# A change to a kernel

A Trainium2 kernel in raw Bass. Each change is traced through the code before it is run; then its result is given, and at the end why.

## The kernel

This version passes the check below. Parts that the changes do not touch are left out, as marked.

~~~python
from contextlib import ExitStack
import concourse.bass as bass
from concourse import mybir
ALU = mybir.AluOpType
ACT = mybir.ActivationFunctionType
AX = mybir.AxisListType
F32 = mybir.dt.float32
F32R = mybir.dt.float32r
EPS = 1e-5
PI = 3.14159265358979
ROUND = 12582912.0
TWO_PI_HI = 6.28125
# ... lines 13 to 15 left out
def audio_tower(nc, x, w_real, w_imag, phases, ln_w, ln_b, in_w, in_b, conv_w, conv_b, xproj_w,
                dtproj_w, dtproj_b, D_param, out_w, out_b, gate_w, gate_b, W1, b1, W2, b2, out):
    B, S, CIN = x.shape
    COUT, _, K = w_real.shape
    SO = S - K + 1
    NL, D, DI2 = in_w.shape
    DI = DI2 // 2
    DS = (xproj_w.shape[2] - dtproj_w.shape[1]) // 2
    RK = dtproj_w.shape[1]
    E, _, H = W1.shape
    G = 4
    NCH = B // G
    UI = S // 2
    U = (SO + 1) // 2
    JT = K // 2 + 1
# ... lines 31 to 36 stand in the diff
    with ExitStack() as ctx:
        def sb(name, shape, dt=F32):
            return ctx.enter_context(nc.sbuf_tensor(name, shape, dt))
        def sem(name):
            return ctx.enter_context(nc.semaphore(name))
        bank = [ctx.enter_context(nc.psum_tensor(f"bank{i}", [128, 512], F32)) for i in range(8)]
        HEAD = bank[0]
        RING = [[bank[1], bank[2]], [bank[3], bank[4]]]
        HID = [bank[5], bank[6]]
        YB = bank[7]
        ident = sb("ident", [128, 128])
# ... lines 48 to 52 left out
        b1c = vcol[:, 6 * NL:6 * NL + E]
# ... lines 54 to 66 left out
        inh = sb("inh", [128, NL, DI2], F32R)
        inl = sb("inl", [128, NL, DI2], F32R)
# ... lines 69 to 76 left out
        owd = sb("owd", [DI, NL, D])
        obr = sb("obr", [U, NL, D])
# ... lines 79 to 82 left out
        rank = sb("rank", [U, E])
        w1f = sb("w1f", [128, E, H])
# ... lines 85 to 91 stand in the diff
        r1m = sb("r1m", [U, NB])
        xs = sb("xs", [UI, G, 128])
# ... lines 94 to 96 left out
        ct = sb("ct", [U, TD])
# ... lines 98 to 110 left out
        base = sb("base", [U, 2, TD])
        base_t = sb("base_t", [U, 2, TD])
        at = [sb(f"at{i}", [128, 2 * HALF], F32R) for i in range(3)]
# ... lines 114 to 136 left out
        lsel = sb("lsel", [U, NB, E])
        lsh = sb("lsh", [U, NB, E])
        lex = sb("lex", [U, NB, E])
# ... lines 140 to 147 stand in the diff
        s_w = sem("weights_in")
        s_id = sem("ident_ready")
        s_pz = sem("pool_consts")
# ... lines 151 to 161 left out
        weights_ready = sem("weights_ready")
        s_x = sem("x_in")
        s_out = sem("out_stored")
        xt_ready = sem("xt_ready")
        xh_ready = sem("xh_ready")
        xl_ready = sem("xl_ready")
        conv_done = sem("conv_done")
        cf_ready = sem("cf_ready")
        t1_done = sem("t1_done")
        c_saved = sem("c_saved")
        ln_sum = [sem(f"ln_sum{i}") for i in range(3)]
        ln_d = [sem(f"ln_d{i}") for i in range(3)]
        ln_sq = [sem(f"ln_sq{i}") for i in range(3)]
        ln_ve = [sem(f"ln_ve{i}") for i in range(3)]
        ln_var = [sem(f"ln_var{i}") for i in range(3)]
        ln_small = [sem(f"ln_small{i}") for i in range(3)]
        ln_a = [sem(f"ln_a{i}") for i in range(3)]
        ln_hi = [sem(f"ln_hi{i}") for i in range(3)]
        ln_lo = [sem(f"ln_lo{i}") for i in range(3)]
        base_part = [sem(f"base_part{i}") for i in range(2)]
        base_ready = [sem(f"base_ready{i}") for i in range(2)]
        t2_done = [sem(f"t2_done{i}") for i in range(3)]
        at_a = [sem(f"at_a{i}") for i in range(3)]
        at_b = [sem(f"at_b{i}") for i in range(3)]
        in_done = [sem(f"in_done{i}") for i in range(2)]
        xc_ready = [sem(f"xc_ready{i}") for i in range(2)]
        sg_ready = [sem(f"sg_ready{i}") for i in range(2)]
        u0_ready = [sem(f"u0_ready{i}") for i in range(2)]
        bc_done = [sem(f"bc_done{i}") for i in range(2)]
        bm_ready = [sem(f"bm_ready{i}") for i in range(2)]
        bcp_ready = [sem(f"bcp_ready{i}") for i in range(2)]
        bc_ready = [sem(f"bc_ready{i}") for i in range(2)]
        dt_done = [sem(f"dt_done{i}") for i in range(2)]
# ... lines 195 to 197 left out
        dt_ready = [sem(f"dt_ready{i}") for i in range(2)]
        u1_ready = [sem(f"u1_ready{i}") for i in range(2)]
        o0_done = [sem(f"o0_done{i}") for i in range(2)]
        o1_done = [sem(f"o1_done{i}") for i in range(2)]
        zy_ready = [sem(f"zy_ready{i}") for i in range(2)]
        zb_ready = [sem(f"zb_ready{i}") for i in range(2)]
        z_ready = [sem(f"z_ready{i}") for i in range(2)]
        gate_done = sem("gate_done")
        lgt_ready = sem("lgt_ready")
        lsh_ready = sem("lsh_ready")
        lex_ready = sem("lex_ready")
        gate_step = sem("gate_step")
        cw_ready = sem("cw_ready")
        cwT_done = sem("cwT_done")
        cwT_ready = sem("cwT_ready")
        b2_done = sem("b2_done")
        acc_init = sem("acc_init")
        hid_done = sem("hid_done")
        gelu_done = sem("gelu_done")
# ... lines 217 to 222 stand in the diff
            (vrow[2 * NL:3 * NL, :], conv_w[:, conv_w.shape[1] - 1, :]),
            (vrow[3 * NL:4 * NL, :], conv_b),
            (vrow[4 * NL:5 * NL, :], dtproj_b),
            (vrow[5 * NL:6 * NL, :], D_param),
            (vrow[6 * NL:6 * NL + E, :], b1),
            (wr_s[:, :], w_real.rearrange("o i k -> o (i k)")),
            (wi_s[:, :], w_imag.rearrange("o i k -> o (i k)")),
            (ph[:, 0, :], phases.rearrange("(a k) -> a k", a=1).broadcast_to([COUT, K])),
# ... lines 231 to 239 left out
        for h in range(2):
            weight_loads.append((vrow[6 * NL + E:7 * NL + E, h * D:(h + 1) * D], ln_w))
            weight_loads.append((vrow[7 * NL + E:8 * NL + E, h * D:(h + 1) * D], ln_b))
            weight_loads.append((inw[h * D:(h + 1) * D, :, :], in_w.rearrange("l d n -> d l n")))
            weight_loads.append((gwf[h * D:(h + 1) * D, :], gate_w))
            weight_loads.append((w1f[h * D:(h + 1) * D, :, :], W1.rearrange("e d h -> d e h")))
        NW = 16 * (len(weight_loads) + NB)
        @block.sync
        def _(sp):
            for dst, src in weight_loads:
# ... lines 250 to 258 stand in the diff
                sp.dma_start(out_pairs[:, bass.ds(c * G, G), :],
# ... lines 260 to 274 stand in the diff
            for e in range(E):
                pool.memset(rank[:, e:e + 1], float(E - e)).then_inc(s_pz, 1)
            pool.memset(ident[:, :], 0.0).then_inc(s_id, 1)
# ... lines 278 to 284 stand in the diff
            def td(a):
                return a.rearrange("u (n d) -> u n d", d=D)
# ... lines 287 to 293 stand in the diff
                pool.wait_ge(ln_small[i], c * n + 1)
                pool.tensor_tensor(r1q[:, :], lnr[:, i, :], lnr[:, i, :], ALU.mult).then_inc(ln_small[i], 1)
                pool.wait_ge(ln_small[i], c * n + 2)
                pool.tensor_tensor(r1v[:, :], r1q[:, :], lnvar[:, i, :], ALU.mult).then_inc(ln_small[i], 1)
                pool.wait_ge(ln_small[i], c * n + 3)
                pool.tensor_tensor(r1m[:, :], r1v[:, :], inv_d[:, :], ALU.mult).then_inc(ln_small[i], 1)
                pool.wait_ge(ln_small[i], c * n + 4)
                pool.tensor_tensor(r1w[:, :], r1m[:, :], eps[:, :], ALU.add).then_inc(ln_small[i], 1)
                pool.wait_ge(ln_small[i], c * n + 5)
                pool.tensor_tensor(r2[:, :], r1w[:, :], nhalf[:, :], ALU.pow).then_inc(ln_small[i], 1)
                pool.wait_ge(ln_small[i], c * n + 6)
# ... lines 305 to 382 stand in the diff
                                   bias=bias_g[:, l:l + 1]).then_inc(sg_ready[l], 1)
# ... lines 384 to 434 stand in the diff
            def link(ins):
                steps[0] += 1
                ins.then_inc(v_w, 1)
                dve.wait_ge(v_w, steps[0])
            dve.wait_ge(s_w, NW)
# ... lines 440 to 486 left out
            dve.nop().then_inc(weights_ready, 1)
            def td(a):
                return a.rearrange("u (n d) -> u n d", d=D)
            def bcast(a, w=D):
# ... lines 491 to 530 stand in the diff
                ln_center(i, c, src)
                ln_variance(i, c)
                ln_scale(i, c)
                ln_split(i, c)
# ... lines 535 to 563 stand in the diff
                    cols = slice(h * HALF, (h + 1) * HALF)
                    dve.wait_ge(ex_ready[l], 2 * c + h + 1)
                    dve.tensor_scalar(ex[l][:, cols], ex[l][:, cols], SOFTPLUS_CAP, None, ALU.min)\
                        .then_inc(exc_ready[l], 1)
            def steps_of_time(l, c):
# ... lines 569 to 575 stand in the diff
                    dve.wait_ge(u0_ready[l], 2 * c + h + 1)
                    dve.tensor_tensor(dt[l][:, cols], dt[l][:, cols], u0[l][:, cols], ALU.mult)\
                        .then_inc(u1_ready[l], 1)
# ... lines 579 to 585 stand in the diff
                dve.tensor_tensor(td(zy[l][:, :]), td(RING[l][1][0:U, :]), bcast(bc[l][:, :]), ALU.mult)\
# ... lines 587 to 597 stand in the diff
                at_step = [0]
                def link(ins):
# ... lines 600 to 604 left out
                ranks = rank[:, :].rearrange("u (a e) -> u a e", a=1).broadcast_to([U, NB, E])
                dve.wait_ge(gate_done, c + 1)
# ... lines 607 to 613 stand in the diff
                link(dve.reduce_max(lkx[:, :], lcd[:, :, :], AX.X))
                link(dve.tensor_tensor(lhot[:, :, :], lcd[:, :, :], spread(lkx), ALU.is_equal))
                link(dve.scalar_tensor_tensor(lg2[:, :, :], lhot[:, :, :], LOGIT_DROP, lgt[:, :, :], ALU.mult, ALU.add))
                link(dve.reduce_max(lmx2[:, :], lg2[:, :, :], AX.X))
                link(dve.tensor_tensor(leq2[:, :, :], lg2[:, :, :], spread(lmx2), ALU.is_equal))
                link(dve.tensor_tensor(lcd2[:, :, :], leq2[:, :, :], ranks, ALU.mult))
                link(dve.reduce_max(lkx2[:, :], lcd2[:, :, :], AX.X))
                link(dve.tensor_tensor(lhot2[:, :, :], lcd2[:, :, :], spread(lkx2), ALU.is_equal))
                dve.tensor_tensor(lsel[:, :, :], lhot[:, :, :], lhot2[:, :, :], ALU.add)
                dve.wait_ge(lex_ready, c + 1)
                link(dve.reduce_sum(lsm[:, :], lex[:, :, :], AX.X))
# ... lines 625 to 661 stand in the diff
            pe.wait_ge(s_w, NW)
            pe.transpose(bank[6][:, 0:NV], vrow[:, :], ident[0:NV, 0:NV]).then_inc(vcol_done, 1)
            pe.wait_ge(vcol_ready, 1)
            for l in range(NL):
                for h in range(2):
                    mm = pe.matmul(bank[3][:, 2 * l + h:2 * l + h + 1], inw[0:D, l, h * DI:(h + 1) * DI],
                                   lnb[0:D, l:l + 1], start=True, stop=True)
            mm.then_inc(inbias_done, 1)
            for l in range(NL):
                mm = pe.transpose(bank[4][0:RK, l * DI:(l + 1) * DI], xpw[:, l, 0:RK], ident[:, :])
            mm.then_inc(xpT_done, 1)
            pe.wait_ge(xpT_ready, 1)
            for l in range(NL):
                mm = pe.matmul(bank[5][:, l * DI:(l + 1) * DI], xpT[:, l, :], dpw[:, l, :], start=True, stop=True)
            mm.then_inc(wdt_done, 1)
            pe.wait_ge(wk_ready, 1)
            for j in range(JT):
                for p in range(2):
                    mm = pe.transpose(bank[j // 4][:, (j % 4) * 128 + p * COUT:(j % 4) * 128 + (p + 1) * COUT],
                                      wk[:, 2 * j + 1 - p:2 * j + 3 - p, :].rearrange("o k i -> o (k i)"),
                                      ident[0:COUT, 0:COUT])
            mm.then_inc(cwp_done, 1)
            pe.wait_ge(weights_ready, 1)
            def cols(n):
# ... lines 686 to 692 stand in the diff
            def conv(c):
                pe.wait_ge(xl_ready, c + 1)
                n = 0
                for w, v in ((cwh, xh), (cwh, xl), (cwl, xh)):
                    for j in range(JT):
                        mm = pe.matmul(HEAD[:, 0:G * U], w[:, j, :], v[:, :, j:j + U],
                                       start=(n == 0), stop=(n == 3 * JT - 1))
                        n += 1
                mm.then_inc(conv_done, 1)
            def transpose_c(c):
                pe.wait_ge(cf_ready, c + 1)
                for g in range(G):
                    mm = pe.transpose(HEAD[0:U, g * 128:(g + 1) * 128], cf[:, g, :], ident[:, :])
                mm.then_inc(t1_done, 1)
            def transpose_rows(i, c, to):
# ... lines 708 to 730 stand in the diff
                    pe.wait_ge(sg_ready[l], 2 * c + h + 1)
                    for n in range(G):
                        mm = pe.matmul(RING[l][h][0:U, n * 128:(n + 1) * 128], xc[l][:, cols(h * G + n)],
                                       xpw[:, l, RK:RK + 2 * DS], start=True, stop=True)
                    mm.then_inc(bc_done[l], 1)
            def project_dt(l, c):
                for h in range(2):
# ... lines 738 to 750 stand in the diff
                                   start=True, stop=True)
                mm.then_inc(o1_done[l], 1)
# ... lines 753 to 769 stand in the diff
            def hidden(e, c):
                for h in range(2):
                    if e:
                        pe.wait_ge(gelu_done, 2 * E * c + 2 * e + h - 1)
                    for k, w in enumerate((w1h, w1l)):
                        mm = pe.matmul(HID[h][:, 0:HALF], w[:, e, :], at[2][:, h * HALF:(h + 1) * HALF],
                                       start=(k == 0), stop=(k == 1))
                    mm.then_inc(hid_done, 1)
            def expert_out(e, c):
                if e:
                    pe.wait_ge(py_ready, E * c + e)
                else:
                    pe.wait_ge(acc_init, c + 1)
                pe.wait_ge(gelu_done, 2 * E * c + 2 * e + 2)
                for n in range(NB):
# ... lines 785 to 808 stand in the diff
        'L0_ffn_gate_b', 'L0_ffn_W1', 'L0_ffn_b1', 'L0_ffn_W2', 'L0_ffn_b2']
# ... lines 810 to 828 left out
~~~

## The check

Each version is built for the chip and then run in the instruction-level simulator with its race detector on. The run must end, and the outputs must be finite and agree with the reference within bounds. A version can fail by a data race, a semaphore race, a deadlock, NaN or inf, wrong values, a read of memory that it has not written, or a refusal by the build. The simulator fills memory that was never written with NaN and refuses most reads of bytes that still belong to an earlier tile.

## Change 1, to the kernel above

~~~diff
--- before.py
+++ after.py
@@ -31,6 +31,7 @@
     NB = 2 * G
     HALF = NB // 2 * U
     TD = NB * D
+    EP = 128 // NB
     xv = x.rearrange("b (v c) i -> v b (c i)", c=2)
     out_pairs = out[:, 0:2 * (U - 1), :].rearrange("b (u c) d -> u b (c d)", c=2)
     out_last = out[:, 2 * (U - 1):SO, :].rearrange("b c d -> c b d")
@@ -85,7 +86,7 @@
         w1h = sb("w1h", [128, E, H], F32R)
         w1l = sb("w1l", [128, E, H], F32R)
         w2s = sb("w2s", [H, E, D])
-        b2d = sb("b2d", [NB * E, NB, D])
+        b2d = sb("b2d", [128, NB, D])
         nhalf = sb("nhalf", [U, NB])
         inv_d = sb("inv_d", [U, NB])
         eps = sb("eps", [U, NB])
@@ -140,8 +141,8 @@
         lsm = sb("lsm", [U, NB])
         lrc = sb("lrc", [U, NB])
         lpw = sb("lpw", [U, NB, E])
-        cwt = sb("cwt", [U, NB, E])
-        cwT = sb("cwT", [NB * E, U])
+        cwt = sb("cwt", [U, NB, EP])
+        cwT = sb("cwT", [128, U])
         gl = [sb(f"gl{i}", [H, 2 * HALF]) for i in range(2)]
         py = [sb(f"py{i}", [U, TD]) for i in range(2)]
         acc = sb("acc", [U, TD])
@@ -217,6 +218,16 @@
         y_done = sem("y_done")
         py_ready = sem("py_ready")
         acc_add = sem("acc_add")
+        def reuse(eng, last, n):
+            if not isinstance(n, int) or n > 0:
+                eng.wait_ge(last, n)
+        def run_steps(eng, step, peeled=0):
+            for t in range(4):
+                step(t, *(t - k if t >= k else None for k in (1, 2, 3)))
+            with eng.Fori(1, NCH - 3 - peeled) as i:
+                step(i + 3, i + 2, i + 1, i)
+            for t in range(NCH - peeled, NCH + 3):
+                step(*(t - k if t - k < NCH else None for k in range(4)))
         block = ctx.enter_context(nc.Block())
         weight_loads = [
             (vrow[0:2 * NL, :], in_b.rearrange("l (h d) -> (l h) d", h=2)),
@@ -250,9 +261,9 @@
                 sp.dma_start(dst, src).then_inc(s_w, 16)
             sp.wait_ge(s_pz, 1)
             for n in range(NB):
-                sp.dma_start(b2d[n * E:(n + 1) * E, n, :], b2).then_inc(s_w, 16)
+                sp.dma_start(b2d[n * EP:n * EP + E, n, :], b2).then_inc(s_w, 16)
             def load(c):
-                sp.wait_ge(xt_ready, c)
+                reuse(sp, xt_ready, c)
                 sp.dma_start(xs[:, :, :], xv[:, bass.ds(c * G, G), :]).then_inc(s_x, 16)
             def store(c):
                 sp.wait_ge(acc_add, (c + 1) * E)
@@ -260,15 +271,18 @@
                              acc[0:U - 1, :].rearrange("u (g n) -> u g n", g=G)).then_inc(s_out, 16)
                 sp.dma_start(out_last[:, bass.ds(c * G, G), :],
                              acc[U - 1:U, :].rearrange("u (g n) -> u g n", g=G)[:, :, 0:D]).then_inc(s_out, 16)
+            def step(h, a, b, f):
+                if h is not None and not (isinstance(h, int) and h == NCH - 1):
+                    load(h + 1)
+                if f is not None:
+                    store(f)
             load(0)
-            with sp.Fori(0, NCH - 1) as c:
-                load(c + 1)
-                store(c)
-            store(NCH - 1)
+            run_steps(sp, step, peeled=1)
             sp.wait_ge(s_out, 32 * NCH)
         @block.gpsimd
         def _(pool):
             pool.memset(b2d[:, :, :], 0.0).then_inc(s_pz, 1)
+            pool.memset(cwt[:, :, :], 0.0).then_inc(s_pz, 1)
             pool.memset(nhalf[:, :], -0.5).then_inc(s_pz, 1)
             pool.memset(inv_d[:, :], 1.0 / D).then_inc(s_pz, 1)
             pool.memset(eps[:, :], EPS).then_inc(s_pz, 1)
@@ -278,7 +292,7 @@
             pool.wait_ge(s_id, 1)
             pool.affine_select(out=ident[:, :], in_=ident[:, :], compare_op=ALU.not_equal, fill=1.0,
                                base=0, pattern=[[-1, 128]], channel_multiplier=1).then_inc(s_id, 1)
-            pool.wait_ge(s_pz, 4 + E)
+            pool.wait_ge(s_pz, 5 + E)
             pool.wait_ge(s_w, NW)
             def bcast(a):
                 return a.rearrange("u (n a) -> u n a", a=1).broadcast_to([U, NB, D])
@@ -287,7 +301,7 @@
             def ln_rows(i, c):
                 n = 1 if i else 7
                 pool.wait_ge(ln_ve[i], c + 1)
-                pool.wait_ge(ln_a[i], c)
+                reuse(pool, ln_a[i], c)
                 pool.tensor_tensor(lnr[:, i, :], lnve[:, i, :], nhalf[:, :], ALU.pow).then_inc(ln_small[i], 1)
                 if i:
                     return
@@ -305,78 +319,99 @@
                 pool.tensor_tensor(r12[:, :], r2[:, :], lnr[:, i, :], ALU.mult).then_inc(ln_small[i], 1)
             def ln_split(i, c):
                 pool.wait_ge(ln_small[i], (c + 1) * (1 if i else 7))
-                pool.wait_ge(t2_done[i], 2 * c)
-                pool.wait_ge(ln_lo[i], c)
+                reuse(pool, t2_done[i], 2 * c)
+                reuse(pool, ln_lo[i], c)
                 pool.tensor_tensor(lhl[:, i, :, 0:D].bitcast(F32R), td(lnd[:, i, :]),
                                    bcast(lnr[:, i, :] if i else r12[:, :]), ALU.mult).then_inc(ln_hi[i], 1)
             def base0(c):
-                pool.wait_ge(zy_ready[0], c)
-                pool.wait_ge(z_ready[0], c)
+                pool.wait_ge(ln_small[0], c * 7 + 1)
+                reuse(pool, base_ready[0], c)
                 pool.tensor_tensor(td(base_t[:, 0, :]), td(lnd[:, 0, :]), bcast(lnr[:, 0, :]), ALU.mult)\
                     .then_inc(base_part[0], 1)
                 pool.wait_ge(base_part[0], c + 1)
+                reuse(pool, zb_ready[0], c)
                 pool.tensor_tensor(td(base[:, 0, :]), td(base_t[:, 0, :]),
                                    obr[:, 0:1, :].broadcast_to([U, NB, D]), ALU.add).then_inc(base_ready[0], 1)
+            def base1_part(c):
+                pool.wait_ge(c_saved, c + 1)
+                reuse(pool, base_ready[1], c)
+                pool.tensor_tensor(td(base_t[:, 1, :]), td(ct[:, :]), obr[:, 1:2, :].broadcast_to([U, NB, D]),
+                                   ALU.add).then_inc(base_part[1], 1)
             def base1(c):
+                pool.wait_ge(base_part[1], c + 1)
                 pool.wait_ge(z_ready[0], c + 1)
-                pool.wait_ge(z_ready[1], c)
-                pool.tensor_tensor(base_t[:, 1, :], z[0][:, :], ct[:, :], ALU.add).then_inc(base_part[1], 1)
-                pool.wait_ge(base_part[1], c + 1)
-                pool.tensor_tensor(td(base[:, 1, :]), td(base_t[:, 1, :]),
-                                   obr[:, 1:2, :].broadcast_to([U, NB, D]), ALU.add).then_inc(base_ready[1], 1)
-            def experts(c):
-                for e in range(E):
-                    pool.wait_ge(py_ready, c * E + e + 1)
-                    if e == 0:
-                        pool.wait_ge(acc_init, c + 1)
-                    pool.wait_ge(acc_add, c * E + e)
-                    pool.tensor_tensor(acc[:, :], acc[:, :], py[e % 2][:, :], ALU.add).then_inc(acc_add, 1)
-            with pool.Fori(0, NCH) as c:
-                ln_rows(0, c)
-                base0(c)
-                ln_split(0, c)
-                ln_rows(1, c)
-                ln_split(1, c)
-                base1(c)
-                ln_rows(2, c)
-                ln_split(2, c)
-                experts(c)
+                reuse(pool, zb_ready[1], c)
+                pool.tensor_tensor(base[:, 1, :], base_t[:, 1, :], z[0][:, :], ALU.add).then_inc(base_ready[1], 1)
+            def add_expert(e, c):
+                pool.wait_ge(py_ready, c * E + e + 1)
+                if e == 0:
+                    pool.wait_ge(acc_init, c + 1)
+                reuse(pool, acc_add, c * E + e)
+                pool.tensor_tensor(acc[:, :], acc[:, :], py[e % 2][:, :], ALU.add).then_inc(acc_add, 1)
+            def step(h, a, b, f):
+                if a is not None:
+                    base1_part(a)
+                if a is not None:
+                    ln_rows(1, a)
+                    ln_split(1, a)
+                if f is not None:
+                    add_expert(0, f)
+                    add_expert(1, f)
+                if h is not None:
+                    ln_rows(0, h)
+                    ln_split(0, h)
+                if f is not None:
+                    add_expert(2, f)
+                    add_expert(3, f)
+                if b is not None:
+                    ln_rows(2, b)
+                    ln_split(2, b)
+                if f is not None:
+                    for e in range(4, E):
+                        add_expert(e, f)
+                if h is not None:
+                    base0(h)
+                if a is not None:
+                    base1(a)
+            run_steps(pool, step)
         @block.scalar
         def _(act):
             act.wait_ge(angles_ready, 1)
             act.activation(cs[:, :, :], phk[:, :, :], ACT.Sin).then_inc(sin_ready, 1)
             def head_hi(c):
                 act.wait_ge(xt_ready, c + 1)
-                act.wait_ge(conv_done, c)
+                reuse(act, conv_done, c)
                 act.copy(xh[:, :, 0:UI], HEAD[:, 0:G * UI].rearrange("p (g v) -> p g v", g=G))\
                     .then_inc(xh_ready, 1)
             def head_conv(c):
                 act.wait_ge(conv_done, c + 1)
-                act.wait_ge(t1_done, c)
+                reuse(act, t1_done, c)
                 act.copy(cf[:, :, :], HEAD[:, 0:G * U].rearrange("p (g u) -> p g u", g=G)).then_inc(cf_ready, 1)
             def head_tok(c):
                 act.wait_ge(t1_done, c + 1)
-                act.wait_ge(base_part[1], c)
+                reuse(act, ln_d[0], c)
+                reuse(act, base_part[1], c)
                 act.copy(ct[:, :], HEAD[0:U, :]).then_inc(c_saved, 1)
             def ln_square(i, c):
                 act.wait_ge(ln_d[i], c + 1)
-                act.wait_ge(ln_var[i], c)
+                reuse(act, ln_var[i], c)
                 act.activation(lnsq[:, i, :], lnd[:, i, :], ACT.Square).then_inc(ln_sq[i], 1)
             def at_second(i, c, src):
                 act.wait_ge(t2_done[i], 2 * c + 2)
                 if i < 2:
-                    act.wait_ge(in_done[i], 4 * c)
+                    reuse(act, in_done[i], 4 * c)
                 else:
-                    act.wait_ge(hid_done, 2 * E * c)
-                    act.wait_ge(gate_done, c)
+                    reuse(act, hid_done, 2 * E * c)
+                    reuse(act, gate_done, c)
                 act.copy(at[i][:, HALF:2 * HALF], src[:, 0:HALF]).then_inc(at_b[i], 1)
-            def silus(l, c):
+            def silu_x(l, c):
                 for h in range(2):
                     act.wait_ge(in_done[l], 4 * c + h + 1)
-                    act.wait_ge(dt_done[l], 2 * c)
-                    act.wait_ge(u0_ready[l], 2 * c)
+                    reuse(act, o0_done[l], c)
+                    reuse(act, u0_ready[l], 2 * c)
                     act.activation(xc[l][:, h * HALF:(h + 1) * HALF], RING[l][h][:, 0:HALF], ACT.Silu,
                                    bias=bias_x[:, l:l + 1], scale=tapw[:, l:l + 1]).then_inc(xc_ready[l], 1)
+            def silu_gate(l, c):
                 for h in range(2):
                     act.wait_ge(in_done[l], 4 * c + h + 3)
                     act.activation(sg[l][:, h * HALF:(h + 1) * HALF], RING[l][h][:, 0:HALF], ACT.Silu,
@@ -384,51 +419,86 @@
             def states(l, c):
                 for h in range(2):
                     act.wait_ge(bc_done[l], 2 * c + h + 1)
-                    act.wait_ge(bcp_ready[l], 2 * c)
+                    reuse(act, bcp_ready[l], 2 * c)
                     act.copy(bm[l][:, h * G:(h + 1) * G, :],
                              RING[l][h][0:U, :].rearrange("u (n s) -> u n s", n=G)[:, :, 0:DS])\
                         .then_inc(bm_ready[l], 1)
-            def softplus(l, c):
+            def softplus_exp(l, c):
                 for h in range(2):
                     act.wait_ge(dt_done[l], 2 * c + h + 1)
-                    act.wait_ge(dt_ready[l], 2 * c)
+                    reuse(act, dt_ready[l], 2 * c)
                     act.activation(ex[l][:, h * HALF:(h + 1) * HALF], RING[l][h][:, 0:HALF], ACT.Exp,
                                    bias=dpb[:, l:l + 1]).then_inc(ex_ready[l], 1)
+            def softplus_ln(l, c):
                 for h in range(2):
                     act.wait_ge(exc_ready[l], 2 * c + h + 1)
                     act.activation(ex[l][:, h * HALF:(h + 1) * HALF], ex[l][:, h * HALF:(h + 1) * HALF],
                                    ACT.Ln, bias=1.0).then_inc(lg_ready[l], 1)
             def gate_exp(c):
                 act.wait_ge(lsh_ready, c + 1)
-                act.wait_ge(cw_ready, c)
+                reuse(act, cw_ready, c)
                 act.activation(lex[:, :, :], lsh[:, :, :], ACT.Exp).then_inc(lex_ready, 1)
-            def gelus(c):
-                for e in range(E):
-                    for h in range(2):
-                        act.wait_ge(hid_done, 2 * E * c + 2 * e + h + 1)
-                        if e >= 2:
-                            act.wait_ge(y_done, E * c + e - 1)
-                        else:
-                            act.wait_ge(y_done, E * c)
-                        act.activation(gl[e % 2][:, h * HALF:(h + 1) * HALF], HID[h][:, 0:HALF], ACT.Gelu,
-                                       bias=b1c[:, e:e + 1]).then_inc(gelu_done, 1)
+            def gelu(e, c):
+                for h in range(2):
+                    act.wait_ge(hid_done, 2 * E * c + 2 * e + h + 1)
+                    if e >= 2:
+                        act.wait_ge(y_done, E * c + e - 1)
+                    else:
+                        reuse(act, y_done, E * c)
+                    act.activation(gl[e % 2][:, h * HALF:(h + 1) * HALF], HID[h][:, 0:HALF], ACT.Gelu,
+                                   bias=b1c[:, e:e + 1]).then_inc(gelu_done, 1)
+            def step(h, a, b, f):
+                if a is not None:
+                    at_second(0, a, RING[0][1])
+                if b is not None:
+                    at_second(1, b, RING[1][1])
+                if a is not None:
+                    silu_x(0, a)
+                if b is not None:
+                    silu_x(1, b)
+                if f is not None:
+                    at_second(2, f, HID[1])
+                if a is not None:
+                    silu_gate(0, a)
+                if b is not None:
+                    silu_gate(1, b)
+                act.preload_act_table_set("natural_log_exp_and_others")
+                if f is not None:
+                    gate_exp(f)
+                if a is not None:
+                    states(0, a)
+                if b is not None:
+                    states(1, b)
+                if h is not None:
+                    head_hi(h)
+                if a is not None:
+                    softplus_exp(0, a)
+                if b is not None:
+                    softplus_exp(1, b)
+                if a is not None:
+                    softplus_ln(0, a)
+                if b is not None:
+                    softplus_ln(1, b)
+                if h is not None:
+                    head_conv(h)
+                    head_tok(h)
+                if f is not None:
+                    gelu(0, f)
+                if a is not None:
+                    ln_square(1, a)
+                if f is not None:
+                    gelu(1, f)
+                if h is not None:
+                    ln_square(0, h)
+                if f is not None:
+                    gelu(2, f)
+                if b is not None:
+                    ln_square(2, b)
+                if f is not None:
+                    for e in range(3, E):
+                        gelu(e, f)
             act.wait_ge(weights_ready, 1)
-            with act.Fori(0, NCH) as c:
-                head_hi(c)
-                head_conv(c)
-                head_tok(c)
-                ln_square(0, c)
-                for l in range(NL):
-                    if l:
-                        ln_square(1, c)
-                    at_second(l, c, RING[l][1])
-                    silus(l, c)
-                    states(l, c)
-                    softplus(l, c)
-                ln_square(2, c)
-                at_second(2, c, HID[1])
-                gate_exp(c)
-                gelus(c)
+            run_steps(act, step)
         @block.vector
         def _(dve):
             steps = [0]
@@ -491,40 +561,40 @@
                 return a.rearrange("u (n a) -> u n a", a=1).broadcast_to([U, NB, w])
             def head_lo(c):
                 dve.wait_ge(xh_ready, c + 1)
-                dve.wait_ge(conv_done, c)
+                reuse(dve, conv_done, c)
                 dve.tensor_tensor(xl[:, :, 0:UI], HEAD[:, 0:G * UI].rearrange("p (g v) -> p g v", g=G),
                                   xh[:, :, 0:UI].bitcast(F32), ALU.subtract).then_inc(xl_ready, 1)
             def ln_center(i, c, src):
                 if i == 0:
                     dve.wait_ge(c_saved, c + 1)
-                    dve.wait_ge(base_part[0], c)
+                    reuse(dve, base_part[0], c)
                 else:
                     dve.wait_ge(z_ready[i - 1], c + 1)
-                dve.wait_ge(ln_d[i], c)
+                reuse(dve, ln_d[i], c)
                 dve.reduce_sum(lnsum[:, i, :], td(src[:, :]), AX.X).then_inc(ln_sum[i], 1)
                 dve.wait_ge(ln_sum[i], c + 1)
-                dve.wait_ge(ln_sq[i], c)
-                dve.wait_ge(ln_a[i], c)
-                dve.wait_ge(ln_hi[i], c)
+                reuse(dve, ln_sq[i], c)
+                reuse(dve, ln_a[i], c)
+                reuse(dve, ln_hi[i], c)
                 dve.scalar_tensor_tensor(td(lnd[:, i, :]), bcast(lnsum[:, i, :]), -1.0 / D, td(src[:, :]),
                                          ALU.mult, ALU.add).then_inc(ln_d[i], 1)
             def ln_variance(i, c):
                 dve.wait_ge(ln_sq[i], c + 1)
-                dve.wait_ge(ln_small[i], c * (1 if i else 7))
-                dve.wait_ge(ln_ve[i], c)
+                reuse(dve, ln_small[i], c * (1 if i else 7))
+                reuse(dve, ln_ve[i], c)
                 dve.reduce_sum(lnvar[:, i, :], td(lnsq[:, i, :]), AX.X).then_inc(ln_var[i], 1)
                 dve.wait_ge(ln_var[i], c + 1)
                 dve.tensor_scalar(lnve[:, i, :], lnvar[:, i, :], 1.0 / D, EPS, ALU.mult, ALU.add)\
                     .then_inc(ln_ve[i], 1)
             def ln_scale(i, c):
                 dve.wait_ge(ln_small[i], (c + 1) * (1 if i else 7))
-                dve.wait_ge(ln_lo[i], c)
+                reuse(dve, ln_lo[i], c)
                 dve.tensor_tensor(td(lna[:, i, :]), td(lnd[:, i, :]), bcast(lnr[:, i, :] if i else r12[:, :]),
                                   ALU.mult).then_inc(ln_a[i], 1)
             def ln_split(i, c):
                 dve.wait_ge(ln_hi[i], c + 1)
                 dve.wait_ge(ln_a[i], c + 1)
-                dve.wait_ge(t2_done[i], 2 * c)
+                reuse(dve, t2_done[i], 2 * c)
                 dve.tensor_tensor(lhl[:, i, :, D:2 * D], td(lna[:, i, :]), lhl[:, i, :, 0:D],
                                   ALU.subtract).then_inc(ln_lo[i], 1)
             def layernorm(i, c, src):
@@ -535,29 +605,29 @@
             def at_first(i, c, src):
                 dve.wait_ge(t2_done[i], 2 * c + 1)
                 if i < 2:
-                    dve.wait_ge(in_done[i], 4 * c)
+                    reuse(dve, in_done[i], 4 * c)
                 else:
-                    dve.wait_ge(hid_done, 2 * E * c)
-                    dve.wait_ge(gate_done, c)
+                    reuse(dve, hid_done, 2 * E * c)
+                    reuse(dve, gate_done, c)
                 dve.tensor_copy(at[i][:, 0:HALF], src[:, 0:HALF]).then_inc(at_a[i], 1)
             def gated(l, c):
                 for h in range(2):
                     cols = slice(h * HALF, (h + 1) * HALF)
                     dve.wait_ge(xc_ready[l], 2 * c + h + 1)
                     dve.wait_ge(sg_ready[l], 2 * c + h + 1)
-                    dve.wait_ge(o0_done[l], c)
-                    dve.wait_ge(u1_ready[l], 2 * c)
+                    reuse(dve, o0_done[l], c)
+                    reuse(dve, u1_ready[l], 2 * c)
                     dve.tensor_tensor(u0[l][:, cols], xc[l][:, cols], sg[l][:, cols], ALU.mult)\
                         .then_inc(u0_ready[l], 1)
             def states(l, c):
                 for h in range(2):
                     dve.wait_ge(bm_ready[l], 2 * c + h + 1)
-                    dve.wait_ge(bc_ready[l], c)
+                    reuse(dve, bc_ready[l], c)
                     dve.tensor_tensor(bcp[l][:, h * G:(h + 1) * G, :],
                                       RING[l][h][0:U, :].rearrange("u (n s) -> u n s", n=G)[:, :, DS:2 * DS],
                                       bm[l][:, h * G:(h + 1) * G, :], ALU.mult).then_inc(bcp_ready[l], 1)
                 dve.wait_ge(bcp_ready[l], 2 * c + 2)
-                dve.wait_ge(zy_ready[l], c)
+                reuse(dve, zy_ready[l], c)
                 dve.reduce_sum(bc[l][:, :], bcp[l][:, :, :], AX.X).then_inc(bc_ready[l], 1)
             def clamp(l, c):
                 for h in range(2):
@@ -569,7 +639,7 @@
                 for h in range(2):
                     cols = slice(h * HALF, (h + 1) * HALF)
                     dve.wait_ge(lg_ready[l], 2 * c + h + 1)
-                    dve.wait_ge(o1_done[l], c)
+                    reuse(dve, o1_done[l], c)
                     dve.scalar_tensor_tensor(dt[l][:, cols], RING[l][h][:, 0:HALF], dpb[:, l:l + 1], ex[l][:, cols],
                                              ALU.add, ALU.max).then_inc(dt_ready[l], 1)
                     dve.wait_ge(dt_ready[l], 2 * c + h + 1)
@@ -579,7 +649,7 @@
             def layer_out(l, c):
                 dve.wait_ge(o0_done[l], c + 1)
                 dve.wait_ge(base_ready[l], c + 1)
-                dve.wait_ge(z_ready[l], c)
+                reuse(dve, z_ready[l], c)
                 dve.tensor_tensor(zb[l][:, :], RING[l][0][0:U, :], base[:, l, :], ALU.add).then_inc(zb_ready[l], 1)
                 dve.wait_ge(o1_done[l], c + 1)
                 dve.wait_ge(bc_ready[l], c + 1)
@@ -587,11 +657,11 @@
                     .then_inc(zy_ready[l], 1)
                 dve.wait_ge(zb_ready[l], c + 1)
                 dve.wait_ge(zy_ready[l], c + 1)
-                dve.wait_ge(ln_d[l + 1], c)
+                reuse(dve, ln_d[l + 1], c)
                 if l == 0:
-                    dve.wait_ge(base_part[1], c)
+                    reuse(dve, base_ready[1], c)
                 else:
-                    dve.wait_ge(acc_init, c)
+                    reuse(dve, acc_init, c)
                 dve.tensor_tensor(z[l][:, :], zy[l][:, :], zb[l][:, :], ALU.add).then_inc(z_ready[l], 1)
             NGS = 15
             def gate(c):
@@ -607,7 +677,7 @@
                 link(dve.tensor_tensor(lgt[:, :, :], YB[0:U, 0:NB * E].rearrange("u (n e) -> u n e", e=E),
                                        gbr[:, :].rearrange("u (a e) -> u a e", a=1).broadcast_to([U, NB, E]), ALU.add))
                 link(dve.reduce_max(lmx[:, :], lgt[:, :, :], AX.X))
-                dve.wait_ge(lex_ready, c)
+                reuse(dve, lex_ready, c)
                 dve.tensor_tensor(lsh[:, :, :], lgt[:, :, :], spread(lmx), ALU.subtract).then_inc(lsh_ready, 1)
                 link(dve.tensor_tensor(leq[:, :, :], lgt[:, :, :], spread(lmx), ALU.is_equal))
                 link(dve.tensor_tensor(lcd[:, :, :], leq[:, :, :], ranks, ALU.mult))
@@ -625,37 +695,97 @@
                 link(dve.reciprocal(lrc[:, :], lsm[:, :]))
                 link(dve.tensor_tensor(lpw[:, :, :], lex[:, :, :], spread(lrc), ALU.mult))
                 assert at_step[0] == NGS
-                dve.wait_ge(py_ready, E * c)
-                dve.tensor_tensor(cwt[:, :, :], lpw[:, :, :], lsel[:, :, :], ALU.mult).then_inc(cw_ready, 1)
+                reuse(dve, py_ready, E * c)
+                dve.tensor_tensor(cwt[:, :, 0:E], lpw[:, :, :], lsel[:, :, :], ALU.mult).then_inc(cw_ready, 1)
+            def expert_base(c):
                 dve.wait_ge(cwT_done, c + 1)
-                dve.wait_ge(b2_done, c)
-                dve.tensor_copy(cwT[:, :], YB[0:NB * E, 0:U]).then_inc(cwT_ready, 1)
+                reuse(dve, b2_done, c)
+                dve.tensor_copy(cwT[:, :], YB[:, 0:U]).then_inc(cwT_ready, 1)
+            def acc_start(c):
                 dve.wait_ge(b2_done, c + 1)
-                dve.wait_ge(s_out, 32 * c)
+                reuse(dve, s_out, 32 * c)
                 dve.tensor_tensor(acc[:, :], YB[0:U, :], z[1][:, :], ALU.add).then_inc(acc_init, 1)
-            def experts(c):
-                for e in range(E):
-                    dve.wait_ge(y_done, c * E + e + 1)
-                    if e >= 2:
-                        dve.wait_ge(acc_add, c * E + e - 1)
-                    else:
-                        dve.wait_ge(acc_add, c * E)
-                    dve.tensor_tensor(td(py[e % 2][:, :]), td(YB[0:U, :]),
-                                      cwt[:, :, e:e + 1].broadcast_to([U, NB, D]), ALU.mult).then_inc(py_ready, 1)
-            with dve.Fori(0, NCH) as c:
-                head_lo(c)
-                for l in range(NL):
-                    layernorm(l, c, z[0] if l else ct)
-                    at_first(l, c, RING[l][0])
-                    gated(l, c)
-                    states(l, c)
-                    clamp(l, c)
-                    steps_of_time(l, c)
-                    layer_out(l, c)
-                layernorm(2, c, z[1])
-                at_first(2, c, HID[0])
-                gate(c)
-                experts(c)
+            def product(e, c):
+                dve.wait_ge(y_done, c * E + e + 1)
+                if e >= 2:
+                    dve.wait_ge(acc_add, c * E + e - 1)
+                else:
+                    reuse(dve, acc_add, c * E)
+                dve.tensor_tensor(td(py[e % 2][:, :]), td(YB[0:U, :]),
+                                  cwt[:, :, e:e + 1].broadcast_to([U, NB, D]), ALU.mult).then_inc(py_ready, 1)
+            def step(h, a, b, f):
+                if a is not None:
+                    at_first(0, a, RING[0][0])
+                if b is not None:
+                    at_first(1, b, RING[1][0])
+                if f is not None:
+                    at_first(2, f, HID[0])
+                if a is not None:
+                    gated(0, a)
+                if f is not None:
+                    gate(f)
+                if b is not None:
+                    gated(1, b)
+                if a is not None:
+                    states(0, a)
+                if b is not None:
+                    states(1, b)
+                if h is not None:
+                    head_lo(h)
+                if f is not None:
+                    expert_base(f)
+                if a is not None:
+                    clamp(0, a)
+                if b is not None:
+                    clamp(1, b)
+                if a is not None:
+                    steps_of_time(0, a)
+                if b is not None:
+                    steps_of_time(1, b)
+                if f is not None:
+                    acc_start(f)
+                if a is not None:
+                    layer_out(0, a)
+                    ln_center(1, a, z[0])
+                if b is not None:
+                    layer_out(1, b)
+                if f is not None:
+                    product(0, f)
+                if h is not None:
+                    ln_center(0, h, ct)
+                if a is not None:
+                    ln_variance(1, a)
+                if f is not None:
+                    product(1, f)
+                if b is not None:
+                    ln_center(2, b, z[1])
+                if h is not None:
+                    ln_variance(0, h)
+                if f is not None:
+                    product(2, f)
+                if a is not None:
+                    ln_scale(1, a)
+                    ln_split(1, a)
+                if f is not None:
+                    product(3, f)
+                if b is not None:
+                    ln_variance(2, b)
+                if h is not None:
+                    ln_scale(0, h)
+                if f is not None:
+                    product(4, f)
+                if h is not None:
+                    ln_split(0, h)
+                if b is not None:
+                    ln_scale(2, b)
+                if f is not None:
+                    product(5, f)
+                if b is not None:
+                    ln_split(2, b)
+                if f is not None:
+                    product(6, f)
+                    product(7, f)
+            run_steps(dve, step)
         @block.tensor
         def _(pe):
             pe.wait_ge(s_id, 2)
@@ -686,7 +816,7 @@
                 return slice(n * U, (n + 1) * U)
             def transpose_x(c):
                 pe.wait_ge(s_x, 16 * (c + 1))
-                pe.wait_ge(c_saved, c)
+                reuse(pe, c_saved, c)
                 for g in range(G):
                     mm = pe.transpose(HEAD[:, g * UI:(g + 1) * UI], xs[:, g, :], ident[0:UI, 0:UI])
                 mm.then_inc(xt_ready, 1)
@@ -708,23 +838,22 @@
                 pe.wait_ge(ln_lo[i], c + 1)
                 for h in range(2):
                     if i < 2:
-                        pe.wait_ge([zb_ready, zy_ready][h][i], c)
+                        reuse(pe, [zb_ready, zy_ready][h][i], c)
                     else:
-                        pe.wait_ge(gelu_done, 2 * E * c)
+                        reuse(pe, gelu_done, 2 * E * c)
                     for n in range(G):
                         mm = pe.transpose(to[h][:, cols(n)], lhl[:, i, h * G + n, :], ident[0:U, 0:U])
                     mm.then_inc(t2_done[i], 1)
-            def project_in(l, c):
-                for m in range(2):
-                    for h in range(2):
-                        if m:
-                            pe.wait_ge(xc_ready[l], 2 * c + h + 1)
-                        else:
-                            pe.wait_ge([at_a, at_b][h][l], c + 1)
-                        for n, w in enumerate((inh, inl)):
-                            mm = pe.matmul(RING[l][h][:, 0:HALF], w[:, l, m * DI:(m + 1) * DI],
-                                           at[l][:, h * HALF:(h + 1) * HALF], start=(n == 0), stop=(n == 1))
-                        mm.then_inc(in_done[l], 1)
+            def project_in(l, m, c):
+                for h in range(2):
+                    if m:
+                        pe.wait_ge(xc_ready[l], 2 * c + h + 1)
+                    else:
+                        pe.wait_ge([at_a, at_b][h][l], c + 1)
+                    for n, w in enumerate((inh, inl)):
+                        mm = pe.matmul(RING[l][h][:, 0:HALF], w[:, l, m * DI:(m + 1) * DI],
+                                       at[l][:, h * HALF:(h + 1) * HALF], start=(n == 0), stop=(n == 1))
+                    mm.then_inc(in_done[l], 1)
             def project_states(l, c):
                 pe.wait_ge(xc_ready[l], 2 * c + 2)
                 for h in range(2):
@@ -738,13 +867,14 @@
                     pe.wait_ge(bcp_ready[l], 2 * c + h + 1)
                     pe.matmul(RING[l][h][:, 0:HALF], wdt[:, l, :], xc[l][:, h * HALF:(h + 1) * HALF],
                               start=True, stop=True).then_inc(dt_done[l], 1)
-            def project_out(l, c):
+            def project_out0(l, c):
                 pe.wait_ge(dt_ready[l], 2 * c + 1)
                 pe.wait_ge(u0_ready[l], 2 * c + 2)
                 for n in range(NB):
                     mm = pe.matmul(RING[l][0][0:U, n * D:(n + 1) * D], u0[l][:, cols(n)], owd[:, l, :],
                                    start=True, stop=True)
                 mm.then_inc(o0_done[l], 1)
+            def project_out1(l, c):
                 pe.wait_ge(u1_ready[l], 2 * c + 2)
                 for n in range(NB):
                     mm = pe.matmul(RING[l][1][0:U, n * D:(n + 1) * D], dt[l][:, cols(n)], ow[:, l, :],
@@ -753,17 +883,17 @@
             def gate(c):
                 pe.wait_ge(at_a[2], c + 1)
                 pe.wait_ge(at_b[2], c + 1)
-                pe.wait_ge(py_ready, E * c)
+                reuse(pe, py_ready, E * c)
                 for n in range(NB):
                     for k, w in enumerate((gwh, gwl)):
                         mm = pe.matmul(YB[0:U, n * E:(n + 1) * E], at[2][:, cols(n)], w[:, :],
                                        start=(k == 0), stop=(k == 1))
                 mm.then_inc(gate_done, 1)
+            def expert_weights(c):
+                pe.wait_ge(cw_ready, c + 1)
+                pe.transpose(YB[:, 0:U], cwt[:, :, :].rearrange("u n e -> u (n e)"), ident[0:U, 0:U])\
+                    .then_inc(cwT_done, 1)
             def expert_bias(c):
-                pe.wait_ge(weights_ready, 1)
-                pe.wait_ge(cw_ready, c + 1)
-                pe.transpose(YB[0:NB * E, 0:U], cwt[:, :, :].rearrange("u n e -> u (n e)"), ident[0:U, 0:U])\
-                    .then_inc(cwT_done, 1)
                 pe.wait_ge(cwT_ready, c + 1)
                 pe.matmul(YB[0:U, :], cwT[:, :], b2d[:, :, :].rearrange("k n d -> k (n d)"),
                           start=True, stop=True).then_inc(b2_done, 1)
@@ -785,24 +915,56 @@
                     mm = pe.matmul(YB[0:U, n * D:(n + 1) * D], gl[e % 2][:, cols(n)], w2s[:, e, :],
                                    start=True, stop=True)
                 mm.then_inc(y_done, 1)
-            with pe.Fori(0, NCH) as c:
-                transpose_x(c)
-                conv(c)
-                transpose_c(c)
-                for l in range(NL):
-                    transpose_rows(l, c, RING[l])
-                    project_in(l, c)
-                    project_states(l, c)
-                    project_dt(l, c)
-                    project_out(l, c)
-                transpose_rows(2, c, HID)
-                gate(c)
-                hidden(0, c)
-                expert_bias(c)
-                for e in range(E):
-                    if e + 1 < E:
-                        hidden(e + 1, c)
-                    expert_out(e, c)
+            def step(h, a, b, f):
+                if a is not None:
+                    transpose_rows(0, a, RING[0])
+                if b is not None:
+                    transpose_rows(1, b, RING[1])
+                if a is not None:
+                    project_in(0, 0, a)
+                if b is not None:
+                    project_in(1, 0, b)
+                if f is not None:
+                    transpose_rows(2, f, HID)
+                if a is not None:
+                    project_in(0, 1, a)
+                if b is not None:
+                    project_in(1, 1, b)
+                if f is not None:
+                    gate(f)
+                if a is not None:
+                    project_states(0, a)
+                if b is not None:
+                    project_states(1, b)
+                if h is not None:
+                    transpose_x(h)
+                if a is not None:
+                    project_dt(0, a)
+                if b is not None:
+                    project_dt(1, b)
+                if f is not None:
+                    expert_weights(f)
+                if h is not None:
+                    conv(h)
+                if f is not None:
+                    expert_bias(f)
+                    hidden(0, f)
+                if h is not None:
+                    transpose_c(h)
+                if a is not None:
+                    project_out0(0, a)
+                if b is not None:
+                    project_out0(1, b)
+                if a is not None:
+                    project_out1(0, a)
+                if b is not None:
+                    project_out1(1, b)
+                if f is not None:
+                    for e in range(E):
+                        if e + 1 < E:
+                            hidden(e + 1, f)
+                        expert_out(e, f)
+            run_steps(pe, step)
 _INS = ['x', 'L0_tok_w_real', 'L0_tok_w_imag', 'L0_tok_phases', 'L0_attn_ln_w', 'L0_attn_ln_b', 'L0_attn_in_w',
         'L0_attn_in_b', 'L0_attn_conv_w', 'L0_attn_conv_b', 'L0_attn_xproj_w', 'L0_attn_dtproj_w',
         'L0_attn_dtproj_b', 'L0_attn_D_param', 'L0_attn_out_w', 'L0_attn_out_b', 'L0_ffn_gate_w',
~~~

### Trace

1. The hunks in order.
 - Constant `EP = 128 // NB`, which is 16 for NB=8.
 - `b2d`, `cwt` and `cwT` widen to 128 rows or columns.
 - Helpers `reuse` and `run_steps` are added.
 - SP: the b2 loads move to rows n*EP, and `load`/`store` go under `step` with peeled=1.
 - Pool: memset of `cwt`, `s_pz` count 5+E, `base0`/`base1_part`/`base1`, `add_expert`, new order.
 - ACT: `head_tok` also waits `ln_d[0]`, `silu_x` waits `o0_done`, silu and softplus are split, one table preload.
 - DVE: `base_ready[1]` guards z[0], the gate tail is split, new order.
 - PE: `project_in` and `project_out` are split, `expert_weights` is separate, new order.

2. Does `run_steps` visit every chunk once? The prologue t=0..3 gives h=0..3, with a, b, f = t-1, t-2, t-3 or None. `Fori(1, NCH - 3)` gives h=4..NCH-1 and f=1..NCH-4. The tail t=NCH..NCH+2 has h=None and ends with f=NCH-1. On SP the loop ends at h=NCH-2, then t=NCH-1 skips the load and stores NCH-4. Loads are 0, 1..4, 5..NCH-1, and stores are 0..NCH-1. This needs NCH of at least 6. B is not printed, so that stays a small residue.

3. Does `reuse` drop a needed wait? It skips only an int 0, which any semaphore already meets. A loop expression always waits, and `isinstance` is tested before the comparison.

4. Expert weights. `cwt` is [U,8,16], so it flattens to 128 columns. The transpose fills `YB[:, 0:U]`, and `cwT` [128,U] meets `b2d` with 128 rows. Row 16n+e holds b2[e] in block n, matching the `cwt` column. Who writes columns 8..15? The pool memset does, with zero, and DVE writes only `0:E`. Is the memset ordered before the DVE write? Pool passes `wait_ge(s_pz, 5 + E)` (b2d, cwt, nhalf, inv_d, eps, E ranks) before any `ln_small` increment. DVE waits `ln_small` in `ln_scale` before its first gate, and PE waits `cw_ready`. The SP loads into `b2d` wait for `s_pz` 1, the first memset. Growth is 256 bytes of `cwt` per partition, since row counts do not change the reservation.

5. `base_t` and `base`. `base0(c)` reads lnd[0] and lnr[0] after ln_small 7c+1. The next lnd[0] write waits `base_part[0]`, and the next lnr write follows Pool's own `base_part[0]` wait. base_t[0] is held by `base_ready[0]` c and base[0] by `zb_ready[0]` c. `base1_part(a)` reads ct after `c_saved` a+1. `head_tok(h)` overwrites ct only after `base_part[1]` h and `ln_d[0]` h, and the latter covers `ln_center`'s reads. `base1` reads z[0], and the next z[0] write waits `base_ready[1]` and `ln_d[1]`. The sum is still z[0]+ct+bias.

6. z[1] lives longer. At step 5, `acc_start(2)` reads z[1] of chunk 2, then `layer_out(1, 3)` writes it after `acc_init` 3. That count is exactly what acc_start(2) supplied, and it stands earlier in the DVE order.

7. xc reuse: `silu_x` now waits `o0_done[l]` c instead of `dt_done` 2c. Is PE finished reading xc? `project_out0` is issued after both `project_dt` matmuls, and the Trainium skill's page on TensorE says matmuls start and complete in program order. The sg rewrite is covered by the `u0_ready` wait in `silu_x`, earlier on ACT.

8. PSUM banks. Chunk a uses RING[0], b uses RING[1], f uses HID and YB, h uses HEAD, so the chunks share no bank. Inside RING[l]:
 - the transposes wait zb and zy;
 - `project_in` m=0 waits at_a/at_b, and m=1 waits xc;
 - states waits sg, and dt waits bcp;
 - out0 waits dt_ready 2c+1, and out1 waits u1 2c+2.
 `in_done` keeps its count, 4c+1..4c+4, after the split. HEAD goes xt, xh, xl, conv, cf, t1, c_saved, each a wait. YB goes gate, cw, cwT_done, cwT_ready, b2, acc_init, y, py. `hidden(0)` has no wait of its own, but PE's `gate(f)` before it waited at_a[2] and at_b[2], the readers of HID.

9. Cycle check, first half of a middle step. T2(f) needs only results of the earlier step. ACT's `at_second(2)` precedes `silu_gate`, and T2 stands on PE before m=1, so this advances. `gate_exp` needs DVE's `lsh_ready`, hence PE `gate`, hence m=1 of b, hence `silu_x(1)`, all earlier. `transpose_x(h)` follows `project_states`; `head_hi` follows ACT states; `head_lo` follows DVE states. DVE `expert_base` needs `expert_weights`, behind `project_dt(1)`, which needs DVE states(1), earlier. `conv` needs `head_lo`, also earlier. `head_conv` follows `softplus_ln(1)`, needing `clamp(1)`, behind `expert_base`, already served.

10. Could `head_tok` wait on Pool for ever? It needs `base_part[1]` h, from `base1_part(h-1)`, the first pool item of this step, which needs `c_saved` h from the last step. The previous Pool step ended with `base1(a-1)`, needing the earlier step's layer_out. No cycle.

11. Second half, by expert. `product(0)` needs y 1, so gelu 0 and hidden(1), with gelu 0 after `head_tok`. `ln_variance(1)` needs ln_square(1), after gelu 0, and `ln_center(1)` was earlier. `product(2)` needs acc_add 1: Pool's add 0 follows rows and split 1, fed by `ln_variance(1)`. `product(3)` needs add 1, before rows 0. `ln_scale(0)` needs rows 0, fed by `ln_variance(0)`. `product(4)` needs add 2, after split 0, whose t2_done[0] 2h came with this step's transposes. `ln_scale(2)` needs rows 2, after add 3, which needs product 3, earlier. `product(5)` needs add 3, `ln_split(2)` on DVE needs Pool's split 2, and `product(6)` needs add 4, which follows it. gelu 3 follows ln_square(2), whose `ln_center(2)` stands before `product(2)`. All go forward.

12. Across steps: `layer_out(1, b)` needs base_ready[1] b+1, from Pool's previous step, and `layer_out(0, a)` needs base0(a), also the previous step. `load(h+1)` needs xt_ready h+1, not a store. Two stores per chunk raise `s_out` by 32, and chunk c+1's adds wait for `s_out` 32(c+1) through `acc_init`, so in-flight counts do not mix.

13. The table preload names a set with Exp and Ln, and the Trainium skill's ScalarE page says copy is filler in every set. Sets for Silu and Gelu come from automatic loads. The builder method itself cannot be judged from the printed lines.

14. Weighing: no race or cycle survives. The riskiest new access is `head_tok` overwriting ct while Pool and DVE may still need it, closed by `reuse(act, base_part[1], c)` and `reuse(act, ln_d[0], c)`. Residual risk is the unprinted NCH and the preload call. The forecast is a pass.

Verdict before the run: it passes the check (chance of passing: 84 in 100).

### Result

The version passed the check.

## Why change 1 passed

A near version failed with a data race:

~~~text
RaceCondition: Single-core race (core 0)
WRITE(z0) without proper synchronization with prior op READ(z0) which is Pool instruction #44, but this WRITE is only synchronized with Pool instructions through #43.
Prior Instruction I-222 :  PL TensorTensor wait:S[z_ready0]>=1 out=[dt.float32@base_set+512:[[1024, 118], [1, 512]]] in=[dt.float32@base_t_set+512:[[1024, 118], [1, 512]], dt.float32@z0_set:[[512, 118], [1, 512]]] op=AluOpType.add  update:S[base_ready1]++1
[cut]
~~~

From that version to this one:

~~~diff
--- before.py
+++ after.py
@@ -390,4 +390,5 @@
             def head_tok(c):
                 act.wait_ge(t1_done, c + 1)
+                reuse(act, ln_d[0], c)
                 reuse(act, base_part[1], c)
                 act.copy(ct[:, :], HEAD[0:U, :]).then_inc(c_saved, 1)
@@ -659,5 +660,5 @@
                 reuse(dve, ln_d[l + 1], c)
                 if l == 0:
-                    reuse(dve, base_part[1], c)
+                    reuse(dve, base_ready[1], c)
                 else:
                     reuse(dve, acc_init, c)
~~~

The place most easily broken is the rewrite of `z0`. Before the change, the Pool instruction that raised `base_part[1]` read `z[0]` itself, so `dve.wait_ge(base_part[1], c)` protected the next write in `layer_out(0, c)`. The change reorders the sum. `base1_part` now raises `base_part[1]` after reading `ct` and `obr` but not `z[0]`, and `base1` reads `z[0]` in the later instruction, which raises `base_ready[1]`. The guard moves with the read: `reuse(dve, base_ready[1], c)`. The other reader of `z[0]`, `ln_center(1, a, z[0])`, is held by `reuse(dve, ln_d[l + 1], c)`.

The near version kept `base_part[1]` there. Its message names the unprotected reader, a Pool add of `base_t` and `z0` with `update:S[base_ready1]++1`. The write was ordered only through Pool instruction #43, while the read is #44. The deciding rule comes from the message and the code: a wait covers a read only if the count follows that reading instruction.

The other differing line, `reuse(act, ln_d[0], c)` in `head_tok`, is not tied to the message. ACT already waits `ln_d[0]` for `c` in `ln_square(0, c - 1)` one step earlier, so this wait is likely redundant. A run with only that line removed is not run.

The trace in hindsight. The forecast was right. Step 5 decided it: it placed the read of ct in `base1_part` and the read of z[0] in `base1`, and found that "the next z[0] write waits `base_ready[1]` and `ln_d[1]`".

Step 14 ranked the `ct` overwrite as the riskiest access. The run of the near version points to `z0` instead, which step 14 does not name. For the DVE reads of `ct`, the earlier `ln_square` wait already serves.

Step 2 left NCH of at least 6 open, because B is not printed, and step 13 left the builder method `preload_act_table_set` open. The pass settles both for the checked shapes only. It shows nothing about the preload on a chip.

To carry over. When one engine's sum is split or reordered into two instructions with separate semaphores, check for each buffer which instruction now reads it last, and that the overwriting engine waits for a count that follows that instruction.
